# Attention start-up and FFN entry: a separate semaphore for the last key chunk, an earlier clear of the second hidden buffer, and a shorter path from the layer norm to the router input

A Trainium2 kernel in raw Bass, reviewed for correctness before it was run.

## The reference

~~~python
import numpy as np
import jax
import jax.numpy as jnp
def _softmax(x, axis=-1):
    return jax.nn.softmax(x, axis=axis)
def _gelu(x):
    return jax.nn.gelu(x, approximate=True)
def _silu(x):
    return jax.nn.silu(x)
def _sigmoid(x):
    return jax.nn.sigmoid(x)
def _layernorm(x, axis=-1, eps=1e-05):
    m = jnp.mean(x, axis=axis, keepdims=True)
    v = jnp.var(x, axis=axis, keepdims=True)
    return (x - m) / jnp.sqrt(v + eps)
def _scatter_add(tgt, idx, src, axis=0):
    return tgt.at[idx].add(src)
def _segment_sum(src, seg, n):
    return jax.ops.segment_sum(src, seg, n)
kernel_name = 'mk_xattn_ffn_d1_seqx_r8_5e642c'
def setup_inputs(seed: int=0):
    np.random.seed(seed)
    _w = jnp.asarray
    def _rec_inputs():
        import jax
        import jax.numpy as jnp
        _rk = jax.random.key(seed)
        x = -0.0005207 + 1.001 * jax.random.normal(jax.random.fold_in(_rk, 1), (1, 1024, 128), jnp.float32)
        _lenS = 1024 - jax.random.randint(jax.random.fold_in(_rk, 7), (1,), 0, max(1, 1024 // 4) + 1, jnp.int32)
        _lenS2 = 6404 - jax.random.randint(jax.random.fold_in(_rk, 8), (1,), 0, max(1, 6404 // 4) + 1, jnp.int32)
        _ctx_1024P = jax.random.normal(jax.random.fold_in(_rk, 11), (1, 16, 128), jnp.float32)
        _ctx_1024c = jax.random.dirichlet(jax.random.fold_in(_rk, 511), 0.3 * jnp.ones((16,), jnp.float32), (1, 6404))
        _ctx_1024t = jnp.einsum('bsk,bkd->bsd', _ctx_1024c, _ctx_1024P)
        _ctx_1024t = _ctx_1024t * jax.lax.rsqrt(jnp.mean(jnp.square(_ctx_1024t)) + 1e-12) * 0.953939
        ctx_1024 = 4.13588e-05 + 0.999923 * (_ctx_1024t + 0.3 * jax.random.normal(jax.random.fold_in(_rk, 611), (1, 6404, 128), jnp.float32))
        _validS = jnp.arange(1024)[None, :] < _lenS[:, None]
        _validS2 = jnp.arange(6404)[None, :] < _lenS2[:, None]
        _causal = jnp.tril(jnp.ones((1024, 1024), dtype=bool))
        mask_BxS2_bk0 = jnp.logical_not(jnp.broadcast_to(_validS2[:, :], (1, 6404)))
        return (x, ctx_1024, mask_BxS2_bk0)
    x, ctx_1024, mask_BxS2_bk0 = _rec_inputs()
    def _L0_xattn_setup():
        import jax, jax.numpy as jnp
        import numpy as np
        DIM = 128
        NUM_HEADS = 16
        HEAD_DIM = DIM // NUM_HEADS
        SCALE = HEAD_DIM ** (-0.5)
        EPS = 1e-05
        def _layernorm(x, w, b):
            mu = jnp.mean(x, axis=-1, keepdims=True)
            var = jnp.mean(jnp.square(x - mu), axis=-1, keepdims=True)
            return (x - mu) * jax.lax.rsqrt(var + EPS) * w + b
        def _split_heads(x):
            B, L, _ = x.shape
            return x.reshape(B, L, NUM_HEADS, HEAD_DIM).transpose(0, 2, 1, 3)
        key = jax.random.key(seed)
        ks = jax.random.split(key, 12)
        B, Lq, Lk = (4, 64, 256)
        inp = {'query': jax.random.normal(ks[0], (B, Lq, DIM), jnp.float32), 'context': jax.random.normal(ks[1], (B, Lk, DIM), jnp.float32), 'context_mask': jax.random.randint(ks[2], (B, Lk), 0, 2).astype(bool), 'qn_w': jnp.ones((DIM,), jnp.float32), 'qn_b': jnp.zeros((DIM,), jnp.float32), 'cn_w': jnp.ones((DIM,), jnp.float32), 'cn_b': jnp.zeros((DIM,), jnp.float32)}
        std = DIM ** (-0.5)
        for i, name in enumerate(['q', 'k', 'v', 'o']):
            inp[f'W{name}'] = jax.random.normal(ks[3 + i], (DIM, DIM), jnp.float32) * std
            inp[f'b{name}'] = jnp.zeros((DIM,), jnp.float32)
        return inp
    _L0_xattn_all = _L0_xattn_setup()
    _L0_xattn_in = {k: v for k, v in _L0_xattn_all.items() if k in ('qn_w', 'qn_b', 'cn_w', 'cn_b', 'Wq', 'bq', 'Wk', 'bk', 'Wv', 'bv', 'Wo', 'bo')}
    del _L0_xattn_all
    def _L0_ffn_setup():
        import jax, jax.numpy as jnp
        import numpy as np
        DIM = 128
        HIDDEN = 256
        N_EXPERTS = 8
        TOP_K = 2
        EPS = 1e-06
        def rms_norm(x, scale, eps=EPS):
            ms = jnp.mean(jnp.square(x.astype(jnp.float32)), axis=-1, keepdims=True)
            s = scale.astype(jnp.float32) * jax.lax.rsqrt(ms + eps)
            return x * s.astype(x.dtype)
        def moe_linear(xf, ids, W):
            E = W.shape[0]
            out = jnp.zeros((xf.shape[0], W.shape[1]), dtype=xf.dtype)
            for e in range(E):
                out = out + jnp.where((ids == e)[:, None], xf @ W[e].T, 0.0)
            return out
        key = jax.random.key(seed)
        k1, k2, k3, k4 = jax.random.split(key, 4)
        x = jax.random.normal(k1, (4, 512, DIM), dtype=jnp.float32)
        norm_scale = jnp.ones((DIM,), dtype=jnp.float32)
        w_router = jax.random.normal(k2, (N_EXPERTS, DIM), dtype=jnp.float32) / np.sqrt(DIM)
        lim_up = np.sqrt(6.0 / (DIM + 2 * HIDDEN))
        w_up = jax.random.uniform(k3, (N_EXPERTS, 2 * HIDDEN, DIM), dtype=jnp.float32, minval=-lim_up, maxval=lim_up)
        lim_dn = np.sqrt(6.0 / (HIDDEN + DIM))
        w_down = jax.random.uniform(k4, (N_EXPERTS, DIM, HIDDEN), dtype=jnp.float32, minval=-lim_dn, maxval=lim_dn)
        return {'x': x, 'norm_scale': norm_scale, 'w_router': w_router, 'w_up': w_up, 'w_down': w_down}
    _L0_ffn_all = _L0_ffn_setup()
    _L0_ffn_in = {k: v for k, v in _L0_ffn_all.items() if k in ('norm_scale', 'w_router', 'w_up', 'w_down')}
    del _L0_ffn_all
    return {'x': x, 'ctx_1024': ctx_1024, 'mask_BxS2_bk0': mask_BxS2_bk0, 'L0_xattn_qn_w': _L0_xattn_in['qn_w'], 'L0_xattn_qn_b': _L0_xattn_in['qn_b'], 'L0_xattn_cn_w': _L0_xattn_in['cn_w'], 'L0_xattn_cn_b': _L0_xattn_in['cn_b'], 'L0_xattn_Wq': _L0_xattn_in['Wq'], 'L0_xattn_bq': _L0_xattn_in['bq'], 'L0_xattn_Wk': _L0_xattn_in['Wk'], 'L0_xattn_bk': _L0_xattn_in['bk'], 'L0_xattn_Wv': _L0_xattn_in['Wv'], 'L0_xattn_bv': _L0_xattn_in['bv'], 'L0_xattn_Wo': _L0_xattn_in['Wo'], 'L0_xattn_bo': _L0_xattn_in['bo'], 'L0_ffn_norm_scale': _L0_ffn_in['norm_scale'], 'L0_ffn_w_router': _L0_ffn_in['w_router'], 'L0_ffn_w_up': _L0_ffn_in['w_up'], 'L0_ffn_w_down': _L0_ffn_in['w_down']}
def reference(x, ctx_1024, mask_BxS2_bk0, L0_xattn_qn_w, L0_xattn_qn_b, L0_xattn_cn_w, L0_xattn_cn_b, L0_xattn_Wq, L0_xattn_bq, L0_xattn_Wk, L0_xattn_bk, L0_xattn_Wv, L0_xattn_bv, L0_xattn_Wo, L0_xattn_bo, L0_ffn_norm_scale, L0_ffn_w_router, L0_ffn_w_up, L0_ffn_w_down):
    import jax
    import jax.numpy as jnp
    def _L0_xattn_ref(query, context, context_mask, qn_w, qn_b, cn_w, cn_b, Wq, bq, Wk, bk, Wv, bv, Wo, bo):
        import jax, jax.numpy as jnp
        import numpy as np
        DIM = 128
        NUM_HEADS = 16
        HEAD_DIM = DIM // NUM_HEADS
        SCALE = HEAD_DIM ** (-0.5)
        EPS = 1e-05
        def _layernorm(x, w, b):
            mu = jnp.mean(x, axis=-1, keepdims=True)
            var = jnp.mean(jnp.square(x - mu), axis=-1, keepdims=True)
            return (x - mu) * jax.lax.rsqrt(var + EPS) * w + b
        def _split_heads(x):
            B, L, _ = x.shape
            return x.reshape(B, L, NUM_HEADS, HEAD_DIM).transpose(0, 2, 1, 3)
        B, Lq, _ = query.shape
        fully_masked = jnp.all(context_mask, axis=1)
        mask = context_mask.at[:, 0].set(jnp.where(fully_masked, False, context_mask[:, 0]))
        qn = _layernorm(query, qn_w, qn_b)
        cn = _layernorm(context, cn_w, cn_b)
        q = _split_heads(qn @ Wq.T + bq)
        k = _split_heads(cn @ Wk.T + bk)
        v = _split_heads(cn @ Wv.T + bv)
        logits = jnp.einsum('bhqd,bhkd->bhqk', q * SCALE, k)
        logits = jnp.where(mask[:, None, None, :], -jnp.inf, logits)
        attn = jax.nn.softmax(logits, axis=-1)
        out = jnp.einsum('bhqk,bhkd->bhqd', attn, v)
        out = out.transpose(0, 2, 1, 3).reshape(B, Lq, DIM)
        return out @ Wo.T + bo
    def _L0_ffn_ref(x, norm_scale, w_router, w_up, w_down):
        import jax, jax.numpy as jnp
        import numpy as np
        DIM = 128
        HIDDEN = 256
        N_EXPERTS = 8
        TOP_K = 2
        EPS = 1e-06
        def rms_norm(x, scale, eps=EPS):
            ms = jnp.mean(jnp.square(x.astype(jnp.float32)), axis=-1, keepdims=True)
            s = scale.astype(jnp.float32) * jax.lax.rsqrt(ms + eps)
            return x * s.astype(x.dtype)
        def moe_linear(xf, ids, W):
            E = W.shape[0]
            out = jnp.zeros((xf.shape[0], W.shape[1]), dtype=xf.dtype)
            for e in range(E):
                out = out + jnp.where((ids == e)[:, None], xf @ W[e].T, 0.0)
            return out
        B, S, D = x.shape
        skip = x
        xn = rms_norm(x, norm_scale)
        scores = (xn @ w_router.T).astype(jnp.float32)
        scores_topk, idx = jax.lax.top_k(scores, TOP_K)
        weights = jax.nn.softmax(scores_topk, axis=-1)
        xf = jnp.broadcast_to(xn[..., None, :], (B, S, TOP_K, D)).reshape(-1, D)
        ids = idx.reshape(-1)
        up = moe_linear(xf, ids, w_up)
        u, gate = jnp.split(up, 2, axis=-1)
        h = u * jax.nn.silu(gate)
        down = moe_linear(h, ids, w_down)
        down = down.reshape(B, S, TOP_K, D)
        out = jnp.sum(down * weights[..., None].astype(down.dtype), axis=-2)
        return out + skip
    x = x + _L0_xattn_ref(_layernorm(x, axis=-1), ctx_1024, mask_BxS2_bk0, L0_xattn_qn_w, L0_xattn_qn_b, L0_xattn_cn_w, L0_xattn_cn_b, L0_xattn_Wq, L0_xattn_bq, L0_xattn_Wk, L0_xattn_bk, L0_xattn_Wv, L0_xattn_bv, L0_xattn_Wo, L0_xattn_bo)
    x = x + _L0_ffn_ref(_layernorm(x, axis=-1), L0_ffn_norm_scale, L0_ffn_w_router, L0_ffn_w_up, L0_ffn_w_down)
    return x
_drawn_inputs = setup_inputs
def setup_inputs(seed=0):
    import zlib
    import numpy as np
    out = dict(_drawn_inputs(seed))
    spreads = {'L0_xattn_qn_w': (1.0, 0.2),
     'L0_xattn_qn_b': (0.0, 0.414),
     'L0_xattn_cn_w': (1.0, 0.2),
     'L0_xattn_cn_b': (0.0, 0.1),
     'L0_xattn_bq': (0.0, 0.454),
     'L0_xattn_bk': (0.0, 0.8),
     'L0_xattn_bv': (0.0, 0.1),
     'L0_xattn_bo': (0.0, 0.1),
     'L0_ffn_norm_scale': (1.0, 0.2)}
    factors = {}
    for name, (base, spread) in spreads.items():
        noise = np.random.default_rng([zlib.crc32(name.encode()), seed]).standard_normal(out[name].shape)
        drawn = base * np.exp(spread * noise) if base else spread * noise
        out[name] = jnp.asarray(drawn.astype(out[name].dtype))
    for name, factor in factors.items():
        out[name] = (out[name] * factor).astype(out[name].dtype)
    return out
~~~

## The kernel before

This version passed the check below.

Parts that the change does not touch are left out, as marked.

~~~python
from contextlib import ExitStack
import numpy as np
import concourse.bass as bass
from concourse import mybir
from concourse.alu_op_type import AluOpType as ALU
F32 = mybir.dt.float32
BF16 = mybir.dt.bfloat16
I32 = mybir.dt.int32
U8 = mybir.dt.uint8
U32 = mybir.dt.uint32
ACT = mybir.ActivationFunctionType
AX_X = mybir.AxisListType.X
P = 128
QUERIES, KEYS, DIM, HEADS = 1024, 6404, 128, 16
HEAD = DIM // HEADS
SCALE = HEAD ** -0.5
EXPERTS, HIDDEN = 8, 256
EPS_LN, EPS_RMS = 1e-5, 1e-6
BANK = 512
QT = QUERIES // P
QC = QUERIES // BANK
CHUNKS = -(-KEYS // BANK)
KT = CHUNKS * 4
ATT_T = -(-KEYS // P)
ATT_K = ATT_T * P
STEP_T = 3
STEPS = ATT_T // STEP_T
PAIRS = HEADS // 2
UNITS = 4
GROUP = 3
GROUPS = STEP_T * UNITS // GROUP
GW = GROUP * BANK
PARTS = 3
VW = HEAD + 1
ROW_MASK, ROW_SHIFT = 96, 97
MASKED = -1e30
HALF_RANGE = 60.0
STAT_GROUPS = 4
STAT_T = KT // STAT_GROUPS
assert ATT_T % STEP_T == 0 and KT % STAT_GROUPS == 0 and PARTS * PARTS * HEAD <= ROW_MASK
C_IDENT, C_BLOCK, C_IOTA = 0, P, P + HEADS
C_SEL = C_IOTA + EXPERTS
C_W = C_SEL + UNITS
W_Q, W_K, W_V, W_O, W_R = 0, DIM, 2 * DIM, 3 * DIM, 4 * DIM
W_W = W_R + EXPERTS
COLS = ["qn_w", "qn_b", "cn_w", "cn_b", "bq", "bk", "bv", "ns"]
def build(nc, x, ctx, mask, consts, weights, cols, bo, w_up, w_down, out, half_range=HALF_RANGE):
    kparts_dram = nc.dram_tensor("kparts_dram", [HEADS, PARTS * HEAD, KT * P], BF16).ap()
    qparts_dram = nc.dram_tensor("qparts_dram", [PARTS, DIM, QUERIES], BF16).ap()
    attn_dram = nc.dram_tensor("attn_dram", [HEADS, VW, QUERIES], F32).ap()
    with ExitStack() as es:
        def sb(name, shape, dt=F32):
            return es.enter_context(nc.sbuf_tensor(name, shape, dt))
        def sem(name):
            return es.enter_context(nc.semaphore(name))
        banks = es.enter_context(nc.psum_tensor("banks", [P, 8, BANK], F32))
# ... lines 57 to 63 left out
        v_all = sb("v_all", [P, KT, HEADS, VW])
        kaug = sb("kaug", [P, 2, 2, ATT_K], BF16)
        qaug = sb("qaug", [P, HEADS, QUERIES], BF16)
        probs = sb("probs", [P, STEP_T * UNITS * BANK])
# ... lines 68 to 78 left out
        st6 = sb("st6", [P, KT + QT, 6])
        mean = sb("mean", [P, KT + QT])
        tmp = sb("tmp", [P, 4, KT + QT])
        sd = sb("sd", [P, KT + QT])
        rstd = sb("rstd", [P, KT + QT])
        neg = sb("neg", [P, KT])
        small = sb("small", [P, 16])
# ... lines 86 to 102 left out
        LATE = 2 * QUERIES
# ... lines 104 to 106 left out
        def late_view(k):
            return late[:, k * QUERIES:(k + 1) * QUERIES]
        den_b, attn_raw, attnT, x1, zf, acc, xs, xnT, hT_all, sg_all = (late_view(k) for k in range(10))
        tiles = lambda v: v.rearrange("p (t d) -> p t d", d=DIM)
        hT = [late_view(8).rearrange("p (j n) -> p j n", j=2), late_view(10).rearrange("p (j n) -> p j n", j=2)]
        sg = sg_all.rearrange("p (b n) -> p b n", b=2)
        sc8 = sb("sc8", [P, QT, 8])
# ... lines 114 to 120 left out
        STORED = DIM - 2 * HEAD
# ... lines 122 to 167 left out
        a_ready = sem("a_ready")
        gram_ready = sem("gram_ready")
        gram_set = sem("gram_set")
        gram_projected = sem("gram_projected")
        bias_summed = sem("bias_summed")
        bias_taken = sem("bias_taken")
        bias_split = sem("bias_split")
        gram_q_ready = sem("gram_q_ready")
        range_summed = sem("range_summed")
        range_ready = sem("range_ready")
        range_turned = sem("range_turned")
        flag_ready = sem("flag_ready")
        max_keys_loaded = sem("max_keys_loaded")
        max_scores_ready = sem("max_scores_ready")
        max_taken = sem("max_taken")
        max_pair_done = sem("max_pair_done")
        max_found = sem("max_found")
        max_turned = sem("max_turned")
        max_split = sem("max_split")
        max_ready = sem("max_ready")
        bias_shift_loaded = sem("bias_shift_loaded")
        max_shift_loaded = sem("max_shift_loaded")
        sums_cleared = sem("sums_cleared")
        keys_loaded = [sem(f"keys_loaded{s}") for s in range(2)]
        pair_started = sem("pair_started")
        scores_ready = sem("scores_ready")
        probs_ready = sem("probs_ready")
        v_staged = sem("v_staged")
        step_summed = sem("step_summed")
        o_copied = sem("o_copied")
        o_floored = sem("o_floored")
        bias_projected = sem("bias_projected")
        o_stored = [sem(f"o_stored{s}") for s in range(2)]
        sums_ready = sem("sums_ready")
        wo_last_zeroed = sem("wo_last_zeroed")
        wo_last_loaded = sem("wo_last_loaded")
        last_sums = sem("last_sums")
        last_projected = sem("last_projected")
        attn_loaded = [sem(f"attn_loaded{c}") for c in range(QC)]
        attn_ready = sem("attn_ready")
        out_projected = sem("out_projected")
        zf_ready = sem("zf_ready")
        squares_ready = sem("squares_ready")
        xs_ready = sem("xs_ready")
        xs_turned = sem("xs_turned")
        xn_ready = sem("xn_ready")
        routed = sem("routed")
        top_ready = sem("top_ready")
        ratio_ready = sem("ratio_ready")
# ... lines 217 to 219 left out
        silu_ready = sem("silu_ready")
        h_ready = sem("h_ready")
        down_ready = sem("down_ready")
        acc_done = sem("acc_done")
        out_stored = sem("out_stored")
        dram_tiles = lambda a: a.rearrange("(t p) d -> p t d", p=P)
        KAUG_DMAS = 2
        STORE = 2 * UNITS * 16
        def load_keys(eng, pair, slot, done, first=0, n=ATT_K):
            for hh in range(2):
                src = kparts_dram[bass.ds(2 * pair + hh, 1), :, bass.ds(first, n)]
                eng.dma_start(kaug[0:PARTS * PARTS * HEAD, slot, hh, bass.ds(first, n)],
                              src.to_broadcast([PARTS, PARTS * HEAD, n])).then_inc(done, 16)
        BODY_CHUNKS = CHUNKS - 1
        LEAD = 2
# ... lines 235 to 240 left out
        def _(sp):
# ... lines 242 to 245 left out
                             (bo_b[:], bo.partition_broadcast(P))):
                sp.dma_start(dst, src).then_inc(small_loaded, 16)
            sp.dma_start(mask_u8[:], mask).then_inc(mask_loaded, 16)
            ct = dram_tiles(ctx)
            for g in range(STAT_GROUPS):
                sp.dma_start(ctx_in[:, g * STAT_T:(g + 1) * STAT_T, :],
                             ct[:, g * STAT_T:(g + 1) * STAT_T, :]).then_inc(ctx_loaded[g], 16)
            sp.wait_ge(kaug_set, 1)
            sp.wait_ge(mask_ready, 1)
            for s in range(2):
                for hh in range(2):
                    sp.dma_start(kaug[ROW_MASK:ROW_MASK + 1, s, hh, :],
                                 mask_row[0:ATT_T, :]).then_inc(fixed_rows, 16)
            sp.wait_ge(qpart_ready, 3)
            sp.dma_start(qparts_dram.rearrange("a f n -> f a n"), qpart).then_inc(qparts_stored, 16)
            def load_queries(a):
                for b in range(PARTS):
                    r = a * PARTS * HEAD + b
                    sp.dma_start(qaug[r:r + PARTS * (HEAD - 1) + 1:PARTS, :, :],
                                 qparts_dram[a].rearrange("(h d) n -> d h n", d=HEAD)).then_inc(qaug_loaded, 16)
            def store_kparts(i, b):
                sp.wait_ge(parts_made, PARTS * through(i))
                sp.dma_start(kparts_dram[:, :, bass.ds(i * BANK, BANK)].rearrange("h (d b) n -> (h d) b n", b=PARTS),
                             kpart[:, b, :, :]).then_inc(kparts_stored[b], 16)
            def load_chunk(i, j, b, n=BANK):
                sp.wait_ge(kparts_stored[b], 16 * (j + 2))
                sp.sem_inc(chunks_stored, 1)
                load_keys(sp, 0, 0, keys_loaded[0], i * BANK, n)
            def load_shift(parts, done):
                for a in range(PARTS):
                    sp.dma_start(qaug[ROW_SHIFT + a:ROW_SHIFT + a + 1, :, :], parts[:, a, :]).then_inc(done, 16)
            store_kparts(0, 0)
            sp.wait_ge(qparts_stored, 16)
            sp.wait_ge(qaug_zeroed, 2)
            load_queries(0)
            store_kparts(1, 1)
            load_chunk(0, 0, 0)
            load_queries(1)
            store_kparts(2, 0)
            load_chunk(1, 0, 1)
            load_queries(2)
            sp.wait_ge(bias_split, 1)
            load_shift(bias_part, bias_shift_loaded)
            with sp.Fori(1, BODY_CHUNKS // 2) as j:
                for b in range(2):
                    store_kparts(2 * j + b + 1, 1 - b)
                    load_chunk(2 * j + b, j, b)
            load_chunk(BODY_CHUNKS, BODY_CHUNKS // 2, 0, ATT_K - BODY_CHUNKS * BANK)
            sp.wait_ge(chunks_stored, CHUNKS)
            sp.wait_ge(bias_shift_loaded, 16 * PARTS)
            for s in range(2):
                sp.dma_start(wup[:, s, :], w_up[s]).then_inc(wup_loaded[s], 16)
            sp.dma_start(wdown[:, 1:, :, :], w_down).then_inc(experts_loaded, 16)
            sp.wait_ge(flag_ready, 1)
            bounded = sp.value_load(flag[0:1, 0:1], min_val=0, max_val=1)
            with sp.If(bounded == 0):
                with sp.Fori(0, PAIRS) as pair:
                    sp.wait_ge(max_pair_done, pair + 1)
                    load_keys(sp, pair, 1, max_keys_loaded)
                sp.wait_ge(max_pair_done, PAIRS + 1)
                sp.wait_ge(max_split, 4 * QC)
                load_shift(shift_part, max_shift_loaded)
            load_keys(sp, 1, 1, keys_loaded[1])
            def store_sums(pair, s):
                sp.wait_ge(sums_ready, pair + 1)
                for g in range(UNITS):
                    head, n, at = bass.ds(2 * pair + g // QC, 1), slice(g % QC * BANK, (g % QC + 1) * BANK), 32 * g
                    sp.dma_start(attn_dram[head, 0:HEAD, n], o_sb[at:at + HEAD, s, :]).then_inc(o_stored[s], 16)
                    sp.dma_start(attn_dram[head, HEAD:VW, n], r_sb[at + HEAD:at + VW, s, :]).then_inc(o_stored[s], 16)
            def reload_keys(pair, s):
                sp.wait_ge(pair_started, pair)
                load_keys(sp, pair, s, keys_loaded[s])
            store_sums(0, 0)
            sp.wait_ge(wo_last_zeroed, 1)
# ... lines 320 to 329 left out
            for s in range(2):
                sp.wait_ge(o_stored[s], STORE * (PAIRS // 2 + 1))
            sp.wait_ge(pair_started, PAIRS)
            for c in range(QC):
                n = slice(c * BANK, (c + 1) * BANK)
# ... lines 335 to 341 left out
            for half in range(2):
                sp.wait_ge(acc_done, half + 1)
                n = slice(half * 4, half * 4 + 4)
                sp.dma_start(dram_tiles(out)[:, n, :], tiles(acc)[:, n, :]).then_inc(out_stored, 16)
            sp.wait_ge(out_stored, 32)
        @blk.gpsimd
        def _(pool):
# ... lines 349 to 359 left out
            def norm_chunk(i, b):
                pool.wait_ge(turned, passed(i))
                each = [P, 4, DIM]
                pool.tensor_tensor(z[:, b, :, :], ctx_in[:, bass.ds(4 * i, 4), :],
                                   rstd[:, bass.ds(4 * i, 4)].unsqueeze(2).to_broadcast(each), ALU.mult)\
                    .then_inc(z_scaled, 1)
                pool.wait_ge(z_scaled, i + 1)
# ... lines 367 to 372 left out
            pool.wait_ge(neg_ready, STAT_GROUPS)
            with pool.Fori(1, BODY_CHUNKS // 2) as j:
                for b in range(2):
                    norm_chunk(2 * j + b, b)
            norm_chunk(BODY_CHUNKS, 0)
            pool.wait_ge(qparts_stored, 16)
            pool.memset(probs[:, LATE:], 0.0).then_inc(probs_cleared, 1)
        @blk.scalar
        def _(act):
# ... lines 382 to 418 left out
            affine(0, 0)
            with act.Fori(0, BODY_CHUNKS // 2) as j:
                for b in range(2):
                    affine(2 * j + b + 1, 1 - b)
# ... lines 423 to 447 left out
        def _(dve):
# ... lines 449 to 476 left out
            def key_scales(g):
# ... lines 478 to 480 left out
                nc.vector.scalar_tensor_tensor(neg[:, s], mean[:, s], -1.0, rstd[:, s], ALU.mult, ALU.mult)\
                  .then_inc(neg_ready, 1)
            def normed(src, dst, at, each=None):
                for t in range(QT):
                    k = slice(at + t, at + t + 1)
# ... lines 486 to 503 left out
            dve.wait_ge(small_loaded, 64)
            nc.vector.tensor_scalar(a_w[:], W(W_K), C("cn_w"), None, ALU.mult).then_inc(a_ready, 1)
            key_stats(1)
            key_scales(1)
# ... lines 508 to 513 left out
            chain(nc.vector.tensor_tensor(mask_f[0:1, 0:1], mask_f[0:1, 0:1], small[0:1, 4:5], ALU.mult))
            nc.vector.tensor_scalar(mask_row[:], mask_f, MASKED, None, ALU.mult).then_inc(mask_ready, 1)
            dve.wait_ge(gram_ready, 1)
            nc.vector.tensor_tensor(gram[:].rearrange("p (h d) -> p h d", d=HEAD),
                                    banks[:, 6, 0:DIM].rearrange("p (h d) -> p h d", d=HEAD),
                                    block.unsqueeze(2).to_broadcast([P, HEADS, HEAD]), ALU.mult)
            chain(nc.vector.tensor_tensor(small[:, 5:6], banks[:, 6, DIM:DIM + 1], C("bk"), ALU.add))
            nc.vector.tensor_scalar(neg_bias[:], block, small[:, 5:6], -1.0, ALU.mult, ALU.mult).then_inc(gram_set, 1)
            for g in range(2, STAT_GROUPS):
                key_stats(g)
# ... lines 524 to 526 left out
            def split_chunk(i, j, b):
                dve.wait_ge(part1_ready, i + 1)
                dve.wait_ge(parts_made, PARTS * through(i - 1))
                nc.vector.tensor_tensor(rest[:], kf[:, b, :], kpart[:, b, 0, :], ALU.subtract).then_inc(parts_made, 1)
                dve.wait_ge(parts_made, PARTS * through(i) - 2)
                nc.vector.tensor_copy(kpart[:, b, 1, :], rest[:]).then_inc(parts_made, 1)
                dve.wait_ge(parts_made, PARTS * through(i) - 1)
                nc.vector.tensor_tensor(kpart[:, b, 2, :], rest[:], kpart[:, b, 1, :], ALU.subtract)\
                  .then_inc(parts_made, 1)
            dve.wait_ge(q_ready, QC)
            dve.wait_ge(gram_projected, 1)
            nc.vector.tensor_tensor(gram_q.rearrange("p (c n) -> p c n", c=QC), banks[:, 6:8, :],
                                    qT.rearrange("p (c n) -> p c n", c=QC), ALU.mult).then_inc(gram_q_ready, 1)
            dve.wait_ge(bias_summed, 1)
            nc.vector.tensor_copy(bias_shift.rearrange("p (c n) -> p c n", c=QC), banks[0:HEADS, 4:6, :])\
              .then_inc(bias_taken, 1)
            chain(nc.vector.tensor_copy(qpart[:, 0, :], qT))
            chain(nc.vector.tensor_tensor(q_rest, qT, qpart[:, 0, :], ALU.subtract))
            chain(nc.vector.tensor_copy(qpart[:, 1, :], q_rest))
            nc.vector.tensor_tensor(qpart[:, 2, :], q_rest, qpart[:, 1, :], ALU.subtract).then_inc(qpart_ready, 3)
            dve.wait_ge(range_summed, 1)
            nc.vector.tensor_reduce(small[0:HEADS, 7:8], banks[0:HEADS, 6:8, :], mybir.AxisListType.XY, ALU.max)\
# ... lines 549 to 552 left out
            chain(nc.vector.tensor_copy(bias_part[:, 0, :], bias_shift))
            chain(nc.vector.tensor_tensor(bias_rest, bias_shift, bias_part[:, 0, :], ALU.subtract))
            chain(nc.vector.tensor_copy(bias_part[:, 1, :], bias_rest))
            nc.vector.tensor_tensor(bias_part[:, 2, :], bias_rest, bias_part[:, 1, :], ALU.subtract)\
              .then_inc(bias_split, 1)
            with dve.Fori(1, BODY_CHUNKS // 2) as j:
                for b in range(2):
                    split_chunk(2 * j + b, j, b)
            split_chunk(BODY_CHUNKS, BODY_CHUNKS // 2, 0)
            def split_shift(c):
                n = slice(c * BANK, (c + 1) * BANK)
                k = 4 * c
                nc.vector.tensor_copy(shift_part[:, 0, n], shift[:, n]).then_inc(max_split, 1)
                dve.wait_ge(max_split, k + 1)
                nc.vector.tensor_tensor(shift_rest[:, n], shift[:, n], shift_part[:, 0, n], ALU.subtract)\
                  .then_inc(max_split, 1)
                dve.wait_ge(max_split, k + 2)
                nc.vector.tensor_copy(shift_part[:, 1, n], shift_rest[:, n]).then_inc(max_split, 1)
                dve.wait_ge(max_split, k + 3)
                nc.vector.tensor_tensor(shift_part[:, 2, n], shift_rest[:, n], shift_part[:, 1, n], ALU.subtract)\
                  .then_inc(max_split, 1)
            dve.wait_ge(range_turned, 1)
            chain(nc.vector.tensor_reduce(small[0:1, 9:10], banks[0:1, 6, 0:HEADS], AX_X, ALU.max))
            nc.vector.tensor_scalar(flag[0:1, 0:1], small[0:1, 9:10], half_range * abs(half_range) / SCALE ** 2 / DIM,
                                    None, ALU.is_le).then_inc(flag_ready, 1)
            dve.wait_ge(flag_ready, 1)
            bounded = dve.value_load(flag[0:1, 0:1], min_val=0, max_val=1)
            with dve.If(bounded == 0):
                dve.sem_inc(max_taken, 1)
                dve.sem_inc(max_found, 1)
                with dve.Fori(0, HEADS) as h:
                    with dve.Fori(0, QT) as t:
                        for lot in range(3):
                            k = 3 * (QT * h + t) + lot
                            dve.wait_ge(max_scores_ready, k + 1)
                            dve.wait_ge(max_found, QT * h + t + 1)
                            src = banks[:, 0:6, :] if lot < 2 else banks[:, 0, 0:ATT_K - 12 * BANK]
                            nc.vector.tensor_reduce(small[:, 10 + lot:11 + lot], src,
                                                    mybir.AxisListType.XY if lot < 2 else AX_X, ALU.max)\
                              .then_inc(max_taken, 1)
                        dve.wait_ge(max_taken, 3 * (QT * h + t) + 4)
# ... lines 594 to 596 left out
                for c in range(QC):
                    n = slice(c * BANK, (c + 1) * BANK)
                    nc.vector.tensor_tensor(shift[:, n], bias_shift[:, n], banks[0:HEADS, 6 + c, :], ALU.subtract)\
                      .then_inc(max_ready, 1)
                    dve.wait_ge(max_ready, c + 1)
                    split_shift(c)
            nc.vector.memset(banks[:, 6, :], 0.0).then_inc(sums_cleared, 1)
            nc.vector.memset(v_step[:], 0.0).then_inc(v_staged, 1)
            def stage(pair, step):
                nc.vector.tensor_copy(v_step[:], v_all[:, bass.ds(STEP_T * step, STEP_T), bass.ds(2 * pair, 2), :])\
                  .then_inc(v_staged, 1)
            def take_sums(pair, j, s):
# ... lines 609 to 611 left out
            def invert_sums(pair, s):
                nc.vector.tensor_scalar(r_sb[:, s, :], o_sb[:, s, :], 1e-30, None, ALU.max).then_inc(o_floored, 1)
                dve.wait_ge(o_floored, pair + 1)
                nc.vector.reciprocal(r_sb[:, s, :], r_sb[:, s, :]).then_inc(sums_ready, 1)
            chain(nc.vector.tensor_tensor(x_in[:], x_in[:], bo_b[:].unsqueeze(1).to_broadcast([P, QT, DIM]), ALU.add))
            dve.wait_ge(bias_projected, 1)
            chain(nc.vector.tensor_copy(bo_b[:], banks[:, 7, 0:DIM]))
            chain(nc.vector.tensor_tensor(x_in[:], x_in[:], bo_b[:].unsqueeze(1).to_broadcast([P, QT, DIM]), ALU.add))
            nc.vector.memset(wo_last, 0.0).then_inc(wo_last_zeroed, 1)
            nc.vector.memset(wdown[:, 0, :, :], 0.0)
            nc.vector.memset(gate[:, :, 0:1], 0.0)
            with dve.Fori(0, PAIRS // 2) as j:
                for s in range(2):
                    pair = 2 * j + s
                    dve.wait_ge(step_summed, STEPS * pair + 1)
                    take_sums(pair, j, s)
                    nc.vector.memset(banks[:, 6, :], 0.0)
                    stage(pair, 0)
                    invert_sums(pair, s)
                    with dve.Fori(1, STEPS) as step:
                        dve.wait_ge(step_summed, STEPS * pair + step + 1)
                        stage(pair, step)
            for c in range(QC):
                n = slice(c * BANK, (c + 1) * BANK)
                dve.wait_ge(attn_loaded[c], 32)
                nc.vector.tensor_tensor(attnT[0:STORED, n], attn_raw[0:STORED, n], den_b[0:STORED, n], ALU.mult)\
                  .then_inc(attn_ready, 1)
            dve.wait_ge(step_summed, STEPS * PAIRS + 1)
            take_sums(PAIRS, PAIRS // 2, 0)
            for c in range(QC):
                dve.wait_ge(out_projected, c + 1)
                ins = nc.vector.tensor_tensor(tiles(x1)[:, 4 * c:4 * c + 4, :],
                                              banks[:, c, :].rearrange("p (t d) -> p t d", d=DIM),
                                              x_in[:, 4 * c:4 * c + 4, :], ALU.add)
            chain(ins)
            dve.wait_ge(last_sums, 1)
            chain(nc.vector.reciprocal(r_last, banks[:, 7, 0:4 * UNITS].rearrange("p (t u) -> p t u", u=UNITS)))
            for hh in range(2):
                for t in range(4):
                    if hh == 0:
                        dve.wait_ge(last_projected, t + 1)
                    for c in range(QC):
                        u, k = QC * hh + c, 4 * c + t
                        ins = nc.vector.scalar_tensor_tensor(
                            tiles(x1)[:, k, :], banks[:, 2 + t, u * DIM:(u + 1) * DIM], r_last[:, t, u:u + 1],
                            tiles(x1)[:, k, :], ALU.mult, ALU.add)
                chain(ins)
            stats(tiles(x1), 0)
            nc.vector.memset(hT[1], 0.0).then_inc(h_ready, 2)
            dve.wait_ge(sd_ready, 3 + STAT_GROUPS)
            x8 = slice(0, QT)
            chain(nc.vector.reciprocal(rstd[:, x8], sd[:, x8]))
            chain(nc.vector.tensor_tensor(tmp[:, 1, x8], tmp[:, 0, x8], rstd[:, x8], ALU.mult))
            nc.vector.tensor_tensor(tmp[:, 2, x8], tmp[:, 1, x8], rstd[:, x8], ALU.mult).then_inc(squares_ready, 1)
            normed(tiles(x1), tiles(zf), 0)
            dve.wait_ge(sd_ready, 4 + STAT_GROUPS)
            chain(nc.vector.reciprocal(rstd[:, QT:2 * QT], sd[:, QT:2 * QT]))
            for t in range(QT):
                ins = nc.vector.tensor_scalar(tiles(xs)[:, t, :], tiles(zf)[:, t, :], rstd[:, QT + t:QT + t + 1],
                                              None, ALU.mult)
                if t % 4 == 3:
                    ins.then_inc(xs_ready, 1)
            nc.vector.tensor_tensor(acc, x1, zf, ALU.add)
            dve.wait_ge(routed, 1)
            chain(nc.vector.tensor_copy(sc8[:], banks[:, 4, 0:QT * 8].rearrange("p (t e) -> p t e", e=8)))
            for t in range(QT):
                ins = nc.vector.max(top8[:, t, :], sc8[:, t, :])
            chain(ins)
            nc.vector.tensor_tensor(wt2[:, :, 0], top8[:, :, 1], top8[:, :, 0], ALU.subtract).then_inc(top_ready, 1)
            for t in range(QT):
                ins = nc.vector.max_index(idx8[:, t, :], top8[:, t, :], sc8[:, t, :])
            chain(ins)
            chain(nc.vector.tensor_copy(idxf[:], idx8[:, :, 0:2]))
            dve.wait_ge(ratio_ready, 1)
            chain(nc.vector.tensor_scalar(wt2[:, :, 2], wt2[:, :, 1], 1.0, None, ALU.add))
            chain(nc.vector.reciprocal(wt2[:, :, 2], wt2[:, :, 2]))
            nc.vector.tensor_tensor(wt2[:, :, 3], wt2[:, :, 1], wt2[:, :, 2], ALU.mult)
            every = [P, QT, EXPERTS]
            for k in range(2):
                chain(nc.vector.tensor_tensor(pick[:, k, :, :], iota8.unsqueeze(1).to_broadcast(every),
                                              idxf[:, :, k:k + 1].to_broadcast(every), ALU.is_equal))
                chain(nc.vector.tensor_tensor(pick[:, k, :, :], pick[:, k, :, :],
                                              wt2[:, :, 2 + k:3 + k].to_broadcast(every), ALU.mult))
            chain(nc.vector.tensor_tensor(gate[:, :, 1:], pick[:, 0, :, :], pick[:, 1, :, :], ALU.add))
            def hidden(r, u, half):
                dve.wait_ge(up_ready, 2 * r + u + 1)
                dve.wait_ge(silu_ready, 2 * r + u + 1)
                nc.vector.tensor_tensor(hT[half][:, u, :], banks[:, 2 * u, :], sg[:, u, :], ALU.mult)\
                  .then_inc(h_ready, 1)
            def add_expert(r, half, expert):
                dve.wait_ge(down_ready, r + 1)
                for t in range(4):
                    k = 4 * half + t
                    ins = nc.vector.scalar_tensor_tensor(
                        tiles(acc)[:, k, :], banks[:, 4 + half, t * DIM:(t + 1) * DIM], gate[:, k, bass.ds(expert, 1)],
                        tiles(acc)[:, k, :], ALU.mult, ALU.add)
                return ins
            with dve.Fori(0, EXPERTS) as e:
# ... lines 710 to 716 left out
        def _(pe):
            pe.sem_inc(turned, LEAD)
            pe.sem_inc(projected, LEAD)
            pe.wait_ge(small_loaded, 64)
            def turn(dst, src, done):
                for t in range(4):
                    ins = nc.tensor.transpose(dst[:, t * P:(t + 1) * P], src[:, t, :], ident)
                ins.then_inc(done, 1)
            for c in range(QC):
                pe.wait_ge(zq_ready, c + 1)
                turn(banks[:, c, :], tiles(zq2)[:, 4 * c:4 * c + 4, :], zq_turned)
            pe.wait_ge(a_ready, 1)
            nc.tensor.matmul(banks[:, 6, 0:DIM], a_w[:], a_w[:], start=True, stop=True)
# ... lines 730 to 765 left out
            pe.wait_ge(bias_taken, 1)
            with pe.Fori(0, BODY_CHUNKS // 2) as j:
                for b in range(2):
                    turn_chunk(2 * j + b + 1, 1 - b)
                    project(2 * j + b, b)
            project(BODY_CHUNKS, 0)
            pe.wait_ge(range_ready, 1)
            nc.tensor.matmul(banks[0:1, 6, 0:HEADS], small[0:HEADS, 7:8], ident[0:HEADS, 0:HEADS],
                             start=True, stop=True).then_inc(range_turned, 1)
            pe.wait_ge(evacuated, through(CHUNKS - 1))
            pe.wait_ge(bias_shift_loaded, 16 * PARTS)
            pe.wait_ge(qaug_loaded, 16 * PARTS * PARTS)
# ... lines 778 to 781 left out
            with pe.If(bounded == 0):
                pe.sem_inc(max_pair_done, 1)
                with pe.Fori(0, PAIRS) as pair:
                    for hh in range(2):
                        with pe.Fori(0, QT) as t:
                            pe.wait_ge(max_keys_loaded, 16 * KAUG_DMAS * (pair + 1))
                            at = (2 * pair + hh) * QUERIES + t * P
                            for lot in range(3):
                                pe.wait_ge(max_taken, 3 * (QT * (2 * pair + hh) + t) + lot + 1)
                                for k in range(lot * 6 * BANK, min((lot + 1) * 6 * BANK, ATT_K), BANK):
                                    w = min(BANK, ATT_K - k)
                                    ins = nc.tensor.matmul(banks[:, k // BANK % 6, 0:w], queries[:, bass.ds(at, P)],
                                                           kaug[:, 1, hh, k:k + w], start=True, stop=True)
# ... lines 795 to 800 left out
                                           start=True, stop=True)
                ins.then_inc(max_turned, 1)
                pe.wait_ge(max_shift_loaded, 16 * PARTS)
            nc.tensor.matmul(banks[:, 7, 0:DIM], C("bv").to_broadcast([P, P]), W(W_O), start=True, stop=True)\
              .then_inc(bias_projected, 1)
            pe.wait_ge(sums_cleared, 1)
            pe.wait_ge(probs_cleared, 1)
            pe.wait_ge(v_staged, 1)
            def scores(pair, step, s, g):
                pe.wait_ge(probs_ready, GROUPS * (STEPS * pair + step) + g + 1)
                for k in range(GROUP):
                    tile, unit = divmod(GROUP * g + k, UNITS)
                    hh, c = divmod(unit, QC)
                    ins = nc.tensor.matmul(banks[:, GROUP * (g % 2) + k, :],
                                           kaug[:, s, hh, bass.ds((STEP_T * step + tile) * P, P)],
                                           queries[:, bass.ds((2 * pair + hh) * QUERIES + c * BANK, BANK)],
                                           start=True, stop=True)
                ins.then_inc(scores_ready, 1)
            def sums(tile):
                for unit in range(UNITS):
                    at = (tile * UNITS + unit) * BANK
                    ins = nc.tensor.matmul(banks[32 * unit:32 * unit + VW, 6, :], v_step[:, tile, unit // QC, :],
                                           probs[:, at:at + BANK], start=False, stop=False, skip_group_check=True)
                return ins
            def step_of(pair, step, s, started=None):
                scores(pair, step, s, 0)
                sums(1)
                scores(pair, step, s, 1)
                sums(2).then_inc(step_summed, 1)
                scores(pair, step, s, 2)
                scores(pair, step, s, 3)
                pe.wait_ge(v_staged, STEPS * pair + step + 2)
                ins = sums(0)
                if started is not None:
                    ins.then_inc(started, 1)
            pe.sem_inc(probs_ready, 2)
            with pe.Fori(0, PAIRS // 2) as j:
                for s in range(2):
                    pe.wait_ge(keys_loaded[s], 16 * KAUG_DMAS * (j + (1 if s else CHUNKS)))
                    step_of(2 * j + s, 0, s, pair_started)
                    with pe.Fori(1, STEPS) as step:
                        step_of(2 * j + s, step, s)
            pe.wait_ge(probs_ready, GROUPS * STEPS * PAIRS + 2)
            sums(1)
            sums(2).then_inc(step_summed, 1)
            for t in range(QT):
                if t % 4 == 0:
                    pe.wait_ge(attn_ready, t // 4 + 1)
                ins = nc.tensor.matmul(banks[:, t // 4, t % 4 * P:(t % 4 + 1) * P],
                                       attnT[0:STORED, t * P:(t + 1) * P], W(W_O)[0:STORED],
                                       start=True, stop=True)
                if t % 4 == 3:
                    ins.then_inc(out_projected, 1)
            pe.wait_ge(wo_last_loaded, 16 * UNITS)
            pe.wait_ge(o_copied, PAIRS + 1)
            for t in range(4):
                ins = nc.tensor.matmul(banks[:, 7, t * UNITS:(t + 1) * UNITS], o_sb[:, 0, t * P:(t + 1) * P], sel,
                                       start=True, stop=True)
            ins.then_inc(last_sums, 1)
            for t in range(4):
                nc.tensor.matmul(banks[:, 2 + t, :], o_sb[:, 0, t * P:(t + 1) * P],
                                 wo_last.rearrange("p u d -> p (u d)"), start=True, stop=True)\
                  .then_inc(last_projected, 1)
            for c in range(QC):
                pe.wait_ge(xs_ready, c + 1)
                turn(banks[:, 2 + c, :], tiles(xs)[:, 4 * c:4 * c + 4, :], xs_turned)
            pe.wait_ge(xn_ready, QC)
            for t in range(QT):
# ... lines 869 to 871 left out
            def up(j, s, half, u):
                pe.wait_ge(h_ready, 2 * (4 * j + 2 * s + half) + u + 1)
                rhs = xnT[:, half * BANK:(half + 1) * BANK]
                nc.tensor.matmul(banks[:, 2 * u + 1, :], wup[:, s, HIDDEN + u * P:HIDDEN + (u + 1) * P], rhs,
# ... lines 876 to 878 left out
            def down(half, slot):
                for t in range(4):
                    for u in range(2):
                        ins = nc.tensor.matmul(banks[:, 4 + half, t * P:(t + 1) * P], hT[half][:, u, t * P:(t + 1) * P],
                                               wdown[:, bass.ds(slot, 1), u, :], start=(u == 0), stop=(u == 1))
                ins.then_inc(down_ready, 1)
            pe.wait_ge(experts_loaded, 16)
            with pe.Fori(0, EXPERTS // 2) as j:
                for s in range(2):
                    pe.wait_ge(wup_loaded[s], 16 * (j + 1))
                    for half in range(2):
                        up(j, s, half, 0)
                        ins = up(j, s, half, 1)
                        down(1 - half, 2 * j + s + half)
            pe.wait_ge(h_ready, 4 * EXPERTS + 2)
            down(1, EXPERTS)
def kernel(**inputs):
# ... lines 896 to 921 left out
    args = [nc.dram_tensor(k, v.shape, mybir.dt.from_np(v.dtype), kind="ExternalInput").ap()
            for k, v in arrays.items()]
    out = nc.dram_tensor("out", (QUERIES, DIM), F32, kind="ExternalOutput").ap()
# ... lines 925 to 928 left out
~~~

## The change

The edit shortens two waits on the critical path. The attention loop starts once the first twelve key chunks are in SBUF; the thirteenth reports on its own semaphore, which the TensorEngine waits for inside step 0 of the pair. At the entry to the FFN, the zero fill of the second hidden buffer moves ahead of the output projection. The router input `xs` is computed straight from `x1` with the product of the two reciprocal deviations, so building `zf` for the skip path no longer delays the transposes.

~~~diff
--- before.py
+++ after.py
@@ -188,8 +188,9 @@
         bias_shift_loaded = sem("bias_shift_loaded")
         max_shift_loaded = sem("max_shift_loaded")
         sums_cleared = sem("sums_cleared")
         keys_loaded = [sem(f"keys_loaded{s}") for s in range(2)]
+        last_chunk_loaded = sem("last_chunk_loaded")
         pair_started = sem("pair_started")
         scores_ready = sem("scores_ready")
         probs_ready = sem("probs_ready")
         v_staged = sem("v_staged")
@@ -266,12 +267,12 @@
             def store_kparts(i, b):
                 sp.wait_ge(parts_made, PARTS * through(i))
                 sp.dma_start(kparts_dram[:, :, bass.ds(i * BANK, BANK)].rearrange("h (d b) n -> (h d) b n", b=PARTS),
                              kpart[:, b, :, :]).then_inc(kparts_stored[b], 16)
-            def load_chunk(i, j, b, n=BANK):
+            def load_chunk(i, j, b, n=BANK, done=keys_loaded[0]):
                 sp.wait_ge(kparts_stored[b], 16 * (j + 2))
                 sp.sem_inc(chunks_stored, 1)
-                load_keys(sp, 0, 0, keys_loaded[0], i * BANK, n)
+                load_keys(sp, 0, 0, done, i * BANK, n)
             def load_shift(parts, done):
                 for a in range(PARTS):
                     sp.dma_start(qaug[ROW_SHIFT + a:ROW_SHIFT + a + 1, :, :], parts[:, a, :]).then_inc(done, 16)
             store_kparts(0, 0)
@@ -289,9 +290,9 @@
             with sp.Fori(1, BODY_CHUNKS // 2) as j:
                 for b in range(2):
                     store_kparts(2 * j + b + 1, 1 - b)
                     load_chunk(2 * j + b, j, b)
-            load_chunk(BODY_CHUNKS, BODY_CHUNKS // 2, 0, ATT_K - BODY_CHUNKS * BANK)
+            load_chunk(BODY_CHUNKS, BODY_CHUNKS // 2, 0, ATT_K - BODY_CHUNKS * BANK, last_chunk_loaded)
             sp.wait_ge(chunks_stored, CHUNKS)
             sp.wait_ge(bias_shift_loaded, 16 * PARTS)
             for s in range(2):
                 sp.dma_start(wup[:, s, :], w_up[s]).then_inc(wup_loaded[s], 16)
@@ -637,8 +638,9 @@
                 nc.vector.tensor_tensor(attnT[0:STORED, n], attn_raw[0:STORED, n], den_b[0:STORED, n], ALU.mult)\
                   .then_inc(attn_ready, 1)
             dve.wait_ge(step_summed, STEPS * PAIRS + 1)
             take_sums(PAIRS, PAIRS // 2, 0)
+            nc.vector.memset(hT[1], 0.0).then_inc(h_ready, 2)
             for c in range(QC):
                 dve.wait_ge(out_projected, c + 1)
                 ins = nc.vector.tensor_tensor(tiles(x1)[:, 4 * c:4 * c + 4, :],
                                               banks[:, c, :].rearrange("p (t d) -> p t d", d=DIM),
@@ -656,22 +658,22 @@
                             tiles(x1)[:, k, :], banks[:, 2 + t, u * DIM:(u + 1) * DIM], r_last[:, t, u:u + 1],
                             tiles(x1)[:, k, :], ALU.mult, ALU.add)
                 chain(ins)
             stats(tiles(x1), 0)
-            nc.vector.memset(hT[1], 0.0).then_inc(h_ready, 2)
             dve.wait_ge(sd_ready, 3 + STAT_GROUPS)
             x8 = slice(0, QT)
             chain(nc.vector.reciprocal(rstd[:, x8], sd[:, x8]))
             chain(nc.vector.tensor_tensor(tmp[:, 1, x8], tmp[:, 0, x8], rstd[:, x8], ALU.mult))
             nc.vector.tensor_tensor(tmp[:, 2, x8], tmp[:, 1, x8], rstd[:, x8], ALU.mult).then_inc(squares_ready, 1)
-            normed(tiles(x1), tiles(zf), 0)
             dve.wait_ge(sd_ready, 4 + STAT_GROUPS)
             chain(nc.vector.reciprocal(rstd[:, QT:2 * QT], sd[:, QT:2 * QT]))
+            chain(nc.vector.tensor_tensor(rstd[:, QT:2 * QT], rstd[:, QT:2 * QT], rstd[:, x8], ALU.mult))
             for t in range(QT):
-                ins = nc.vector.tensor_scalar(tiles(xs)[:, t, :], tiles(zf)[:, t, :], rstd[:, QT + t:QT + t + 1],
-                                              None, ALU.mult)
+                ins = nc.vector.tensor_scalar(tiles(xs)[:, t, :], tiles(x1)[:, t, :], mean[:, t:t + 1],
+                                              rstd[:, QT + t:QT + t + 1], ALU.subtract, ALU.mult)
                 if t % 4 == 3:
                     ins.then_inc(xs_ready, 1)
+            chain(normed(tiles(x1), tiles(zf), 0))
             nc.vector.tensor_tensor(acc, x1, zf, ALU.add)
             dve.wait_ge(routed, 1)
             chain(nc.vector.tensor_copy(sc8[:], banks[:, 4, 0:QT * 8].rearrange("p (t e) -> p t e", e=8)))
             for t in range(QT):
@@ -821,24 +823,26 @@
                     at = (tile * UNITS + unit) * BANK
                     ins = nc.tensor.matmul(banks[32 * unit:32 * unit + VW, 6, :], v_step[:, tile, unit // QC, :],
                                            probs[:, at:at + BANK], start=False, stop=False, skip_group_check=True)
                 return ins
-            def step_of(pair, step, s, started=None):
+            def step_of(pair, step, s, started=None, more_keys=None):
                 scores(pair, step, s, 0)
                 sums(1)
                 scores(pair, step, s, 1)
                 sums(2).then_inc(step_summed, 1)
                 scores(pair, step, s, 2)
                 scores(pair, step, s, 3)
+                if more_keys is not None:
+                    pe.wait_ge(more_keys, 16 * KAUG_DMAS)
                 pe.wait_ge(v_staged, STEPS * pair + step + 2)
                 ins = sums(0)
                 if started is not None:
                     ins.then_inc(started, 1)
             pe.sem_inc(probs_ready, 2)
             with pe.Fori(0, PAIRS // 2) as j:
                 for s in range(2):
-                    pe.wait_ge(keys_loaded[s], 16 * KAUG_DMAS * (j + (1 if s else CHUNKS)))
-                    step_of(2 * j + s, 0, s, pair_started)
+                    pe.wait_ge(keys_loaded[s], 16 * KAUG_DMAS * (j + (1 if s else BODY_CHUNKS)))
+                    step_of(2 * j + s, 0, s, pair_started, None if s else last_chunk_loaded)
                     with pe.Fori(1, STEPS) as step:
                         step_of(2 * j + s, step, s)
             pe.wait_ge(probs_ready, GROUPS * STEPS * PAIRS + 2)
             sums(1)
~~~

## The check

The check is the build for the chip, then a run in the instruction-level simulator with its race detector on. The run must end, and the outputs must be finite and agree with the reference within bounds. The ways it can end:

A. it passes
B. a data race: two accesses to the same memory (SBUF, PSUM or DRAM) that nothing orders, a PSUM bank conflict among them
C. a semaphore race: a wait that different increments can meet, or an increment or clear that is not ordered with a wait and can change what the wait sees
D. deadlock or hang: instructions wait on each other for ever, whether the build finds the cycle, the simulator stops, or the run times out
E. NaN or inf turns up in an output or on the way
F. wrong values: finite, but they differ from the reference by more than the check allows
G. a read of memory that was never written or still holds another tile's data, or an access out of bounds
H. the build refuses the kernel: no space, an operand or instruction that the hardware rules do not allow, or a check of the builder such as low-precision accumulation
I. the chip stops the program with an error

## The review, before the run

**Key chunks, counts.** `CHUNKS` is 13, `BODY_CHUNKS` 12, `KAUG_DMAS` 2. Chunks 0 to 11 put 12·2·16 = 384 on `keys_loaded[0]`; the last chunk puts 32 on `last_chunk_loaded`. The PE waits for `16 * KAUG_DMAS * (j + BODY_CHUNKS)`, which is 384 at j=0 and 32 more per reload. 384 needs all 24 DMAs. `reload_keys(2, 0)` adds to this semaphore only after `pair_started` reaches 2, so no later increment can stand in. The `more_keys` wait of 32 recurs on each even pair and stays true after the first.

**Key chunks, data.** Step 0 reads key columns 0:384 of each head. The last chunk writes 6144:6528 (`ATT_K` is 6528), so the two are disjoint while it is in flight. Those columns are first read at step 16. The wait sits in step 0, before `sums(0)`.

**Slot reuse.** The reload of slot 0 rewrites the last chunk's columns. It waits for `pair_started`, incremented by the `sums(0)` that follows the `more_keys` wait, so the write-after-write is ordered. The first load of slot 1 reads `kparts_dram` after `chunks_stored` reaches 13, unchanged.

**Deadlock.** The last `load_chunk` depends on `kparts_stored[0]` and `parts_made`. Neither needs the attention loop; the PE has already waited for the last `evacuated` count.

**Early `memset(hT[1])`.** `hT[1]` is `late_view(10)`. The definition of `late` is left out. The loads into views 0 and 1 wait for `pair_started` ≥ `PAIRS`, and eleven fp32 views fit, so it looks like `kaug` reinterpreted. View 10 would then be fp32 columns 10240 to 11264, in slot 1, which pair 7's scores read. The memset follows `dve.wait_ge(step_summed, STEPS * PAIRS + 1)`, that is 137. Steps give 136; the final `sums(2)` gives the last, after every score matmul in PE order. The read is over.

**Early `h_ready`.** It reaches 2 before DVE reads banks 0 to 5 for `x1`, so it no longer protects those reads from `up`, which writes banks 0 to 3, or the first `down`, which writes bank 5. `xs_ready` does: both `turn` calls wait for it, and `xs` comes after `x1`, its chains and the statistics. The PE passes both waits before routing and `up`. Waits of 1 and 2 are still met only by the memset; 3 still needs `hidden`.

**`xs` from `x1`.** `stats(tiles(x1), 0)` uses indices 0 to 7, so `mean[:, t:t+1]` matches `normed(..., 0)`. The second half of `rstd` becomes r2·r1 in a chained instruction, so `(x1 - mean) * r1 * r2` equals the old `zf * r2` up to rounding. `rstd[:, 0:QT]` is untouched and the later `normed` reads it intact. A rounding change could flip a near-tied top-2 choice, but the chance over 1024 rows is small.

**`zf` and `acc`.** `zf` is now written after `xs`; the only visible reader is `acc = x1 + zf`, behind `chain(normed(...))`. `zf_ready` has no visible user, and the old call passed no semaphore either, so no visible signal moved. `squares_ready` needs only `tmp` and `rstd[:, x8]`, so waiting for the second `sd_ready` immediately cannot hang.

**Build.** One semaphore more should leave the total under the 256 on the core, of which some are reserved. Operand shapes are [P,1] fp32 scalars and equal-size tiles. `chain(normed(...))` needs `normed` to return its last instruction; the end of that function is left out. `add_expert` follows that pattern, but this is unproved.

**Least trust.** The return value of `normed`, then the memory behind `late_view(10)`, since neither definition is shown. The shown waits are consistent with both being right.

A 90%, B 3%, C 1%, D 1%, E 0.5%, F 1.5%, G 0.5%, H 2%, I 0.5%.

Forecast: A.

## The result

The version passed the check.

## Which parts matter

Each of these was run through the same check:

- the change without its part at lines 641 to 641 (from `for c in range(QC):`) of the kernel before: deadlocked ("DeadlockException: Deadlock detected! / simulate(): machine quiescent with 14 timeline(s) still parked — deadlock: /   core 0 I-1270: parked on SemWait { wait: SyncWait { sync_type: semaphore, id: 196, ant_name: Some("up_ready"), wait_mode: sem_ge_reg, wait_value: None, wait_reg: Some("DVE_tmp_1267") }, receive_overhead_ns: 11 }")
- the change without its part at lines 660 to 674 (from `nc.vector.memset(hT[1], 0.0).then_inc(h_ready, 2)`) of the kernel before: failed with a data race ("PsumBankConflict: PSUM bank conflict (core 0): PE WRITE(banks) and the earlier Activation READ(banks) both use PSUM bank 1, partitions 0-31, and nothing orders them: the earlier instruction is Activation instruction #612 and engine PE is only synchronized with Activation instructions through #610. Two engines may not access one 2048-byte PSUM bank within the same 32-partition quadrant at the same time, reads included and whether or not their bytes overlap (here partitions 0-127 on Activation and 0-127 on PE): the bank is one single-ported RAM per partiti")
- the change without its part at lines 832 to 840 (from `pe.wait_ge(v_staged, STEPS * pair + step + 2)`) of the kernel before: deadlocked ("DeadlockException: Deadlock detected! / simulate(): machine quiescent with 6 timeline(s) still parked — deadlock: /   core 0 I-2177: parked on SemWait { wait: SyncWait { sync_type: semaphore, id: 96, ant_name: Some("barrier_Pool_Activation_PE_DVE_SP_gather"), wait_mode: sem_ge_imm, wait_value: Some(4), wait_reg: None }, receive_overhead_ns: 8 }")

## Why

Three runs with a part left out bear on the three riskiest places.

**The key-chunk split.** With 13 chunks, `BODY_CHUNKS` is 12 and each chunk takes `KAUG_DMAS` = 2 DMAs of 16. Chunks 0 to 11 give `keys_loaded[0]` 12·32 = 384, and `last_chunk_loaded` gets 32. The PE waits for `16 * KAUG_DMAS * (j + (1 if s else BODY_CHUNKS))`, which is 384 at j=0 and s=0.

The run without lines 832 to 840 restores the old wait of 13·32 = 416. In PE order that wait comes before the first `step_of`, whose `sums(0)` would raise `pair_started`. In SP order `store_sums(0, 0)`, which waits for `sums_ready`, comes before any reload. A reload of slot 0 must also pass `sp.wait_ge(pair_started, pair)` with pair 2. So the PE waits for 32 more counts that SP adds only after the PE has run, and the run deadlocked. The message names a barrier, not `keys_loaded`; the count supplies the link.

The opposite slip is to wait for 384 with the last chunk still on the shared semaphore. Its increments could then stand in for an earlier chunk's (not run). The separate semaphore makes 384 the full total.

**The last columns.** The last chunk fills 6144:6528. With 384 columns per step, step 16 is the first to read them. `pe.wait_ge(more_keys, 16 * KAUG_DMAS)` comes in step 0, before the `sums(0)` that raises `pair_started`. It therefore orders both the later reads and the reload of slot 0. Dropping only that wait was not run.

**The seed of `h_ready`.** `up` waits for `2 * (4 * j + 2 * s + half) + u + 1`. The first two waits, 1 and 2, are met by the memset's `then_inc(h_ready, 2)`; the third needs `hidden`.

The run without the early memset had no seed at all. In DVE order `hidden` waits for `up_ready` before it raises `h_ready`. In PE order `up` waits for `h_ready` before its matmuls. Neither could start, and the report shows a wait parked on `up_ready`.

The run that kept old lines 660 to 674 beside the early memset had two seeds, 4 in all. The waits of 3 and 4 could then pass before `hidden` ran. The report is a PE write against an earlier Activation READ in bank 1, which `up` writes for u = 0. The SiLU code is left out, so naming it as that reader is inference, but bank and engines fit. The seed must be given exactly once.

**The earlier place of the memset.** It follows `dve.wait_ge(step_summed, STEPS * PAIRS + 1)`. That is 137: 136 steps and the closing `sums(2)`, after every score matmul in PE order. Early seeding does not let `up` overwrite banks 0 to 3 before DVE has formed `x1`, because the PE first passes `pe.wait_ge(xs_ready, c + 1)` for both halves.

**The router input.** `rstd[:, QT:2 * QT]` becomes the product of both reciprocals in a chained instruction. The `tensor_scalar` then forms `(x1 - mean)` times that product, equal to the old `zf` times the second reciprocal up to rounding if `normed`, whose body is left out, forms `(x1 - mean)` times `rstd`. `rstd[:, x8]` is not changed, so `normed` still finds it, and `chain(normed(...))` precedes the read of `zf`.

**Not settled.** The run that restored lines 660 to 674 also restored the old `xs` path, so it does not test the new one separately; only the pass does. The definition of `late` is left out, so which bytes `late_view(10)` shares with the keys is inferred from sizes. No timing is shown, so whether the edit saves time is open.

## On a chip

The Trainium skill's "VectorE: DVE Perf Modes" page reports that on trn2 a [P,1] statistic from `tensor_reduce`, used as the next Vector instruction's per-partition scalar, is read stale when no semaphore stands between them. The new `rstd` product, written by `tensor_tensor`, is read as such a scalar, and its order rests on `chain`, whose definition is left out. No chip run or timing is shown.

## The review in hindsight

The forecast was right. Two steps decided it. The first was the count "Chunks 0 to 11 put 12·2·16 = 384 on `keys_loaded[0]`; the last chunk puts 32 on `last_chunk_loaded`", set against the PE's wait of 384. The run that restored the wait of 416 deadlocked, as that count predicts.

The second was "Waits of 1 and 2 are still met only by the memset; 3 still needs `hidden`". The two runs with no seed and with two seeds failed on the two sides of that statement, by deadlock and by a bank conflict.

The review also asked what the early seed stopped protecting and found the replacement in `xs_ready`. It marked the return value of `normed` and the memory behind `late_view(10)` as unproved. The pass shows that `chain(normed(...))` builds and runs; it does not reveal the layout of `late`. No real flaw shows.

## What to carry to other kernels

When one piece of a transfer moves to its own semaphore, recount both sides: the old wait must drop by exactly the moved increments, since a wait left at the old total hung here. Check too that a wait on the new semaphore comes before the first use of the moved piece. When an instruction that seeds a semaphore moves, check that it exists exactly once: with no seed the loop deadlocked, and with two the race detector found a PE write that nothing ordered after an Activation read of the same PSUM bank. The Trainium skill's "DMA: Bandwidth & Descriptors" page warns that a later DMA's increments on a shared semaphore can fill the count for an earlier one, so check that a wait asks for the full total of every DMA that can be in flight on its semaphore, or that the later DMA has its own, or that it is issued only after the earlier ones are known complete, as the reloads here wait for `pair_started`.
